# A change to a kernel

A Trainium2 kernel in raw Bass. Each change is traced through the code before it is run; then its result is given, and at the end why.

## The inputs

From the reference program:

~~~python
kernel_name = 'mk_gnn_resnorm_d2_gnn_r8_d9c200'
~~~

The reference program's inputs, by name, type and shape:

~~~text
x: float32 [1250, 768]
src: int32 [40000]
dst: int32 [40000]
L0_gnn_norm_g: float32 [768]
L0_gnn_norm_b: float32 [768]
L0_gnn_W1: float32 [768, 768]
L0_gnn_a_src1: float32 [4, 192]
L0_gnn_a_dst1: float32 [4, 192]
L0_gnn_b1: float32 [768]
L0_gnn_W2: float32 [768, 192]
L0_gnn_a_src2: float32 [2, 96]
L0_gnn_a_dst2: float32 [2, 96]
L0_gnn_b2: float32 [192]
L0_gnn_Wu: float32 [960, 768]
L0_gnn_bu: float32 [768]
L1_gnn_W1: float32 [768, 768]
L1_gnn_b1: float32 [768]
L1_gnn_W2: float32 [768, 768]
L1_gnn_b2: float32 [768]
~~~

## The kernel

This version passes the check below. Parts that the changes do not touch are left out, as marked.

~~~python
import numpy as np
from contextlib import ExitStack
import concourse.bass as bass
from concourse import mybir
F32, BF16 = mybir.dt.float32, mybir.dt.bfloat16
F16, F32R = mybir.dt.float16, mybir.dt.float32r
I32, U32, U16, I16 = mybir.dt.int32, mybir.dt.uint32, mybir.dt.uint16, mybir.dt.int16
ALU, ACT, AX = mybir.AluOpType, mybir.ActivationFunctionType, mybir.AxisListType
P = 128
N, E, D = 1250, 40000, 768
T = -(-N // P)
NP = T * P
NR = N - (T - 1) * P
KD = D // P
H1, C1 = 4, 192
H2, C2 = 2, 96
O2 = H2 * C2
# ... lines 18 to 26 stand in the diff
USHIFT = UC.bit_length() - 1
PR = UC // 2
assert T * NP < 2 ** 15
UN = -(-CH // UC)
# ... lines 31 to 39 stand in the diff
NYB = 3
EXACT = 4096
EPS = 1e-5
# ... lines 43 to 47 left out
PIECES = [(0, 512), (512, 1024), (1024, NP)]
# ... lines 49 to 52 left out
BIG = 1e6
# ... lines 54 to 62 left out
def build(nc, t_in, out):
    ctx = ExitStack()
    with ctx:
        base = -(-nc.sbuf_base // 64) * 64
        def at(name, shape, dt, offset):
            return nc.alloc_sbuf_tensor_at(name, shape, dt, offset=base + offset)
        R_X = 0
        R_CT = R_X + T * D * 4
        R_MASK = R_CT + T * NP * 2
        R_SPARE = R_MASK + T * NP * 2
        R_G = R_MASK + T * D * 4
        R_BIG = R_G + T * H1 * (C1 + 1) * 4
        R_WP = R_BIG + T * NP * 4
        R_T1 = R_WP + KD * H1 * GW * 4
        R_SM = R_T1 + 15616
        END = nc.sbuf_usable_end - base
        xs = at("xs", [P, T, D], F32, R_X)
        ct = at("ct", [P, T, NP], U16, R_CT)
        ylo_a = at("ylo_a", [P, YA, D], F32R, R_CT)
        ylo_b = at("ylo_b", [P, T - YA, D], F32R, R_T1)
        edges = at("edges", [P, EG, 2, P], I32, R_MASK)
        shi = at("shi", [P, EG, P], I32, R_MASK + 3072)
        slo = at("slo", [P, EG, P], I32, R_MASK + 4608)
# ... lines 86 to 95 stand in the diff
        b1cols = at("b1cols", [HC, NJ, P], F32, R_CT)
        xh0 = at("xh0", [P, D], F32, R_CT + NJ * P * 4)
        mask = at("mask", [P, T, NP], BF16, R_MASK)
        gw1 = at("gw1", [P, KD, D], F32, R_MASK)
        gw1lo = at("gw1lo", [P, KD, D], F32R, R_MASK)
        gw1hi_a = at("gw1hi_a", [P, GA, D], F32R, R_MASK + KD * D * 4)
        gw2hi = at("gw2hi", [P, KD, D], F32R, R_MASK)
        sloT = at("sloT", [P, EC // 2, 2], BF16, R_SPARE + 128)
        keyT = at("keyT", [P, EC // 2, 2], I16, R_SPARE + 128 + 640)
        key = at("key", [P, 2, EC // 2, 2], I16, R_SPARE + 128 + 1920)
        iota = at("iota", [P, P, 2], BF16, R_SPARE + 128 + 3200)
        scrap = at("scrap", [P, NP], BF16, R_SPARE + 128)
# ... lines 108 to 115 left out
        xTd = at("xTd", [P, 2, KD, P], F32, R_T1)
        wux = at("wux", [P, KD, D], F32, R_BIG)
        w1T = at("w1T", [HC, NJ, D], F32, R_BIG + KD * D * 4)
        ctmp = at("ctmp", [P, 2, T, P], F32, R_BIG + 18432)
# ... lines 120 to 127 stand in the diff
        ssB_c = at("ssB_c", [P, NP], F32, R_BIG + (NA - 1) * NP * 4)
        uB = at("uB", [P, 2, 2, NP], F32, R_BIG + NA * NP * 4)
        ctr = at("ctr", [P, T, NP], F32R, R_BIG)
        ct32 = at("ct32", [P, T, NP], F32, R_BIG)
# ... lines 132 to 134 left out
        b2b = at("b2b", [P, O2], F32, R_T1 + 7776)
        a2b = at("a2b", [P, 2, O2], F32, R_T1 + 8544)
        ssB_a = at("ssB_a", [P, H1 - 1, NP], F32, R_WP)
        ssB_d = at("ssB_d", [P, NP], F32, R_G)
        scrap1 = at("scrap1", [P, NP], BF16, R_WP + 15360)
        scrap1b = at("scrap1b", [P, NP], BF16, R_T1 + 7680)
        scrap2b = at("scrap2b", [P, NP], BF16, R_G + 14400)
        uRow = at("uRow", [VR, P], F32R, R_T1 + 12800)
        uLine = at("uLine", [2 * T, P], F32, R_T1 + 12800)
        wuohi = at("wuohi", [P, H2, D], F32R, R_WP + H2 * D * 4)
        wuolo = at("wuolo", [P, H2, D], F32R, R_WP)
        o2Thi = at("o2Thi", [P, 2, H2, P], F32R, R_T1 + 9216)
        o2Tlo = at("o2Tlo", [P, 2, H2, P], F32R, R_T1 + 11264)
# ... lines 148 to 161 stand in the diff
        hpre = at("hpre", [P, 2, HALF], F32, R_T1 + 9216)
        ybuf = at("ybuf", [P, NYB, D], F32, R_T1 + 6144)
        cur = [R_SM]
        def small(name, shape, dt):
            size = int(np.prod(shape[1:])) * (2 if dt in (BF16, F16, I16, U16) else 4)
            o = cur[0]
            cur[0] += -(-size // 32) * 32
            assert cur[0] <= END, (name, cur[0], END)
            return at(name, shape, dt, o)
        identf = small("identf", [P, P], F32)
# ... lines 172 to 187 stand in the diff
        stats = small("stats", [P, T, 2, 6], F32)
        mv = small("mv", [P, T, 2], F32)
        sd = small("sd", [P, T], F32)
        rstd = small("rstd", [P, T], F32)
        epsc = small("epsc", [P, 1], F32)
        farc = small("farc", [P, 1], F32)
        nmr = small("nmr", [P, T], F32)
        ssrc = small("ssrc", [P, H1, T], F32)
        sdst = small("sdst", [P, H1, T], F32)
        s08 = small("s08", [P, H1, T], F32)
        svec = small("svec", [P, VR], F32R)
        uvecs = small("uvecs", [P, VR], F32R)
        sel = small("sel", [VR, H1 * T], F32R)
        mx = small("mx", [P, H1, T], F32)
        zz = small("zz", [P, T], F32)
        em = small("em", [P, T], F32)
# ... lines 204 to 212 left out
        ps = ctx.enter_context(nc.psum_tensor("ps", [P, 8, 512], F32))
# ... lines 214 to 216 left out
        const_a = sem("const_a")
# ... lines 218 to 225 left out
        v_own = sem("v_own")
# ... lines 227 to 230 left out
        base_ps = sem("base_ps")
# ... lines 232 to 240 left out
        unit_ready, unit_used = sem("unit_ready"), sem("unit_used")
        extra_ready, extra_used = sem("extra_ready"), sem("extra_used")
        win_ps, win_out = sem("win_ps"), sem("win_out")
        ct_out = sem("ct_out")
        wu_plus = sem("wu_plus")
        vkeys_set = sem("vkeys_set")
# ... lines 247 to 272 left out
        u_dram = nc.dram_tensor("u_dram", (H1, 2 * NP), F32).ap()
        u_written, u_in = sem("u_written"), sem("u_in")
        def chain(eng, own):
            count = [0]
            def step(ins):
                count[0] += 1
# ... lines 279 to 293 stand in the diff
            return gw1hi_a[:, c, c0:c1] if c < GA else gw1hi_b[:, c - GA, c0:c1]
        def u_pieces(hp):
            return SRC1 if hp == 0 else SRC2 + 6 + 6 * (hp - H1)
# ... lines 297 to 302 left out
        def a_place(f, k):
            c0, c1 = PIECES[k]
            first = 256 if (f, k) == (1, 2) else 0
            return ps[:, A_BANKS[f][k], first:first + c1 - c0]
# ... lines 307 to 320 left out
        def wide_counts(eng):
            eng.wait_ge(wide_ready, 1)
            return nc.values_load(wide[0:1, 0:1], engines=(eng.engine,), min_val=0, max_val=1,
                                  skip_runtime_bounds_check_because="the result of a comparison")
        block = ctx.enter_context(nc.Block())
        @block.sync
        def _(sp):
# ... lines 328 to 336 left out
            for k, a in enumerate((t_in["src"], t_in["dst"])):
                sp.dma_start(edges[:, 0:EG - 1, k, :], a[0:(EG - 1) * P * P].rearrange("(g r e) -> r g e", g=EG - 1, e=P)).then_inc(edges_in, 16)
                sp.dma_start(edges[0:full, EG - 1, k, :], a[(EG - 1) * P * P:(EG - 1) * P * P + full * P].rearrange("(r e) -> r e", e=P)).then_inc(edges_in, 16)
                sp.dma_start(edges[full:full + 1, EG - 1, k, 0:E % P], a[E - E % P:E].rearrange("(r e) -> r e", r=1)).then_inc(edges_in, 16)
# ... lines 341 to 347 left out
            sp.dma_start(rngrow[0:1, :], rngi[:, :]).then_inc(rng_row_in, 16)
            for hp in range(1, H1):
# ... lines 350 to 354 left out
                sp.dma_start(uB[:, hp % 2, :, :].rearrange("p a n -> p (a n)"), u_dram[hp:hp + 1, :].to_broadcast([P, 2 * NP])).then_inc(u_in, 16)
                if hp == 1:
                    sp.wait_ge(mx_done, H1 * T)
                    sp.dma_start(b2b[:, :], t_in["L0_gnn_b2"].rearrange("(a n) -> a n", a=1).to_broadcast([P, O2])).then_inc(l2_in, 16)
                    for k, nm in enumerate(("L0_gnn_a_src2", "L0_gnn_a_dst2")):
                        sp.dma_start(a2b[:, k, :], t_in[nm].rearrange("(a h) c -> a (h c)", a=1).to_broadcast([P, O2])).then_inc(l2_in, 16)
# ... lines 361 to 365 left out
            sp.dma_start(uB[:, (H1 + 1) % 2, :, :].rearrange("p a n -> p (a n)"), u_dram[0:1, :].to_broadcast([P, 2 * NP])).then_inc(u_in, 16)
# ... lines 367 to 372 left out
            sp.dma_start(gb1b[:, :], t_in["L1_gnn_b1"].rearrange("(a n) -> a n", a=1).to_broadcast([P, D])).then_inc(gcn_in, 16)
            sp.dma_start(gb2b[:, :], t_in["L1_gnn_b2"].rearrange("(a n) -> a n", a=1).to_broadcast([P, D])).then_inc(gcn_in, 16)
# ... lines 375 to 383 left out
        def _(pool):
            step = chain(pool, pool_own)
            pool.memset(edges[:, EG - 1, :, :], -1).then_inc(pad_set, 1)
# ... lines 387 to 389 left out
            io = dict(allow_small_or_imprecise_dtypes=True)
            for m in (identf, identb):
                step(pool.memset(m[:, :], 0.0))
                step(pool.affine_select(out=m[:, :], in_=m[:, :], compare_op=ALU.not_equal, fill=1.0, base=0, pattern=[[-1, P]], channel_multiplier=1))
# ... lines 394 to 411 stand in the diff
                    block_k = wu[:, k, k * P:(k + 1) * P]
                    pool.tensor_tensor(block_k, block_k, identf[:, :], ALU.add).then_inc(wu_plus, 1)
# ... lines 414 to 417 left out
            pool.tensor_tensor(wuolo[0:HC, 0, :], wuo[0:HC, 0, :], wuohi[0:HC, 0, :].bitcast(F32), ALU.subtract).then_inc(wuo_lo, 1)
            pool.wait_ge(wuo_lo, 1)
            pool.tensor_tensor(wuolo[0:HC + 1, 1, :], wuo[0:HC + 1, 1, :], wuohi[0:HC + 1, 1, :].bitcast(F32), ALU.subtract).then_inc(wuo_lo, 1)
        @block.vector
        def _(v):
            step = chain(v, v_own)
            S, Dn = edges[:, :, 0, :], edges[:, :, 1, :]
            v.wait_ge(const_a, 1)
            v.wait_ge(edges_in, 96)
            v.tensor_scalar(shi[:, :, :], S, 7, None, ALU.arith_shift_right)
            v.tensor_scalar(slo[:, :, :], S, P - 1, None, ALU.bitwise_and)
            v.tensor_reduce(dminmax[:, 0, :], Dn, AX.X, ALU.max)
            step(v.tensor_reduce(dminmax[:, 1, :], Dn.bitcast(U32), AX.X, ALU.min))
            v.scalar_tensor_tensor(shir[:, :, :], shi[:, :, :], float(NP), Dn, ALU.mult, ALU.add)
            v.tensor_copy(slor[:, :, :], slo[:, :, :])
            for k in range(2):
                for gi in range(EG):
                    last = v.tensor_scalar(diag[:, k, gi * P:(gi + 1) * P], identf[:, :], dminmax[:, k, gi:gi + 1], None, ALU.mult)
            last.then_inc(diag_ready, 1)
# ... lines 437 to 458 stand in the diff
                    for k in range(2):
                        last = v.bn_stats(stats[:, q, k, :], xs[:, q, k * HALF:(k + 1) * HALF])
# ... lines 461 to 465 left out
            def scales(q0, q1):
# ... lines 467 to 470 left out
                v.scalar_tensor_tensor(nmr[:, q0:q1], mv[:, q0:q1, 0:1].rearrange("p t a -> p (t a)"), -1.0, rstd[:, q0:q1], ALU.mult, ALU.mult).then_inc(rstd_ready, 1)
# ... lines 472 to 477 left out
            def maximum(h, q, done):
                if done > 1:
                    v.wait_ge(mx_done, done - 1)
# ... lines 481 to 517 stand in the diff
                        scales(*pair(q))
                    if q == 0 and w == 1:
                        v.wait_ge(cst_ps, 1)
# ... lines 521 to 523 left out
                if last:
                    v.wait_ge(dn_out, 2 * T + 2)
                    a4 = ssrc[:, :, :].rearrange("p h t -> p (h t)")
# ... lines 527 to 539 stand in the diff
            def vstep(ins):
                n_own[0] += 1
                ins.then_inc(v_own, 1)
                v.wait_ge(v_own, n_own[0])
            def give_u(hp):
# ... lines 545 to 549 left out
                vstep(v.tensor_tensor(zz[:, :], mx[:, h, :], sdst[:, h, :], ALU.add))
                vstep(v.scalar_tensor_tensor(em[:, :], zz[:, :], SLOPE, zz[:, :], ALU.mult, ALU.max))
                v.tensor_tensor(uvec[:, 0, :], sdst[:, h, :], em[:, :], ALU.subtract)
                last = v.scalar_tensor_tensor(uvec[:, 1, :], sdst[:, h, :], SLOPE, em[:, :], ALU.mult, ALU.subtract)
# ... lines 554 to 560 left out
                v.tensor_tensor(uvecs[:, VLO:VLO + 2 * T], u, uvecs[:, 0:2 * T].bitcast(F32), ALU.subtract).then_inc(vec_ready, 1)
# ... lines 562 to 573 left out
            v.tensor_reduce(degmax[:, :], deg[:, :], AX.X, ALU.max).then_inc(dmax_ready, 1)
# ... lines 575 to 579 left out
            v.tensor_scalar(wide[0:1, 0:1], zz[0:1, 0:1], float(EXACT), None, ALU.is_gt).then_inc(wide_ready, 1)
            v.wait_ge(sq_ready, 1)
            vstep(v.reciprocal(dinv[:, :], sqd[:, :]))
            v.tensor_tensor(dinv2[:, :], dinv[:, :], dinv[:, :], ALU.mult).then_inc(dinv_ready, 1)
            v.wait_ge(ct_out, T + 2)
            def mult(hp, q):
# ... lines 586 to 588 left out
                v.scalar_tensor_tensor(a, a, HUGE, ct[:, q, 0:N], ALU.min, ALU.mult).then_inc(att_ready, 1)
            def collect(hp):
                wid = (C1 if hp < H1 else C2) + 1
                for b in range(5):
# ... lines 593 to 598 left out
                    for t in range(2):
                        q = 2 * b + t
                        if hp < H1:
                            o = h2x[:, q, :, 0:C2]
                            add = b1w2b[:, :].rearrange("p (o n) -> p o n", o=H2) if hp == 0 else o
                            src = acc[:, t, 0:C1].rearrange("p (o n) -> p o n", o=H2)
                        else:
                            k = hp - H1
                            o = out2[:, q, k * C2:(k + 1) * C2]
                            add = b2b[:, k * C2:(k + 1) * C2]
                            src = acc[:, t, 0:C2]
                        last = v.scalar_tensor_tensor(o, src, rden[:, q:q + 1], add, ALU.mult, ALU.add)
                    last.then_inc(acc_out, 1)
            def head(hp, nxt, before):
# ... lines 613 to 617 left out
                for q in range(T):
# ... lines 619 to 624 left out
                    v.scalar_tensor_tensor(att[:, att_place(n), 0:N], uB[:, hp % 2, 1, 0:N], s08[:, h, q:q + 1], uB[:, hp % 2, 0, 0:N],
                                           ALU.add, ALU.max).then_inc(att_pre, 1)
# ... lines 627 to 651 left out
            v.tensor_tensor(svec[:, VLO:VLO + H2 * T], a2, svec[:, 0:H2 * T].bitcast(F32), ALU.subtract).then_inc(vec_ready, 1)
# ... lines 653 to 664 left out
            def first_weight_low(c0, c1):
                for c in range(c0, c1):
                    v.wait_ge(gw1_hi, c + 1)
                    v.tensor_tensor(gw1lo[:, c, :], gw1[:, c, :], gw1hi(c, 0, D).bitcast(F32), ALU.subtract).then_inc(gw1_lo, 1)
            def half_stats(q, x, k):
                return v.bn_stats(stats[:, q, k, :], x[:, k * HALF:(k + 1) * HALF])
            def norm_tail(q, x, var_sem, sd_sem, dst, done):
# ... lines 672 to 674 left out
                v.tensor_scalar(dst, x, mv[:, q, 0:1], rstd[:, q:q + 1], ALU.subtract, ALU.mult).then_inc(done, 1)
            v.wait_ge(att_used, (H1 + H2) * T)
            def messages(y):
                steps = n_own[0]
                def o2t_low(q):
                    v.wait_ge(o2t_out, q + 1)
                    v.tensor_tensor(o2Tlo[0:HC, q % 2, :, :], ps[0:HC, 5, 0:2 * P].rearrange("p (o n) -> p o n", o=2),
                                    o2Thi[0:HC, q % 2, :, :].bitcast(F32), ALU.subtract).then_inc(o2tlo_out, 1)
                def residual(q):
                    for k in range(2):
# ... lines 685 to 688 left out
                        v.tensor_tensor(xo, ps[:, k, 0:HALF], xo, ALU.add).then_inc(o_out, 1)
# ... lines 690 to 695 left out
                def normalised(q):
                    v.wait_ge(xsd_ready, q + 1)
                    vstep(v.reciprocal(rstd[:, q:q + 1], sd[:, q:q + 1]))
                    v.tensor_scalar(xs[:, q, :], xs[:, q, :], mv[:, q, 0:1], rstd[:, q:q + 1], ALU.subtract, ALU.mult).then_inc(x1_ready, 1)
                def message_low(q):
# ... lines 701 to 703 left out
                    v.scalar_tensor_tensor(ylo(q, 0, D), xs[:, q, :], dinv[:, q:q + 1], y(q, 0, D), ALU.mult, ALU.subtract).then_inc(zlo_out, 1)
                def sums_low(f, place, hi_out, done):
                    for k in range(3):
                        v.wait_ge(hi_out, 3 * f + k + 1)
                        c0, c1 = PIECES[k]
                        v.tensor_tensor(lo_rows(k, f), place(f, k).rearrange("p (t n) -> p t n", n=P),
                                        yhi[:, c0 // P:c1 // P, f * P:(f + 1) * P].bitcast(F32), ALU.subtract).then_inc(done, 1)
# ... lines 711 to 730 left out
                def hidden_low(n):
                    q, k = n // 2, n % 2
                    v.wait_ge(h_out, n + 1)
                    v.scalar_tensor_tensor(ylo(q, k * HALF, (k + 1) * HALF), hpre[:, n % 2, :], dinv[:, q:q + 1],
                                           y(q, k * HALF, (k + 1) * HALF), ALU.mult, ALU.subtract).then_inc(hlo_out, 1)
                for n in range(2 * T):
# ... lines 737 to 740 left out
                    v.scalar_tensor_tensor(hpre[:, n % 2, :], ps[:, H_RING[n % 4], 0:HALF], dinv[:, q:q + 1], gb1b[:, k * HALF:(k + 1) * HALF],
                                           ALU.mult, ALU.add).then_inc(h_pre, 1)
# ... lines 743 to 745 left out
                for f in range(KD):
                    sums_low(f, b_place, bhi_out, blo_out)
                    if f == 1:
                        for c in range(KD):
                            v.wait_ge(gw2_hi, c + 1)
                            v.tensor_tensor(gw2lo[:, c, :], gw2[:, c, :], gw2hi[:, c, :].bitcast(F32), ALU.subtract).then_inc(gw2_lo, 1)
# ... lines 752 to 762 left out
            for q in range(T):
                if q >= NYB:
                    v.wait_ge(stored[q % NYB], 16 * (q // NYB))
                for k in range(2):
                    v.wait_ge(f_ps, 2 * q + k + 1)
                    v.scalar_tensor_tensor(ybuf[:, q % NYB, k * HALF:(k + 1) * HALF], ps[:, F_RING[(2 * q + k) % 4], 0:HALF], dinv[:, q:q + 1],
                                           xs[:, q, k * HALF:(k + 1) * HALF], ALU.mult, ALU.add).then_inc(f_out, 1)
# ... lines 770 to 774 left out
        def _(a):
            def copy(dst, src, done, **kw):
                a.activation(dst, src, ACT.Copy, **kw).then_inc(done, 1)
# ... lines 778 to 793 left out
            def transposed(q, dst):
                for k in range(2):
                    a.wait_ge(tp_ps, 2 * q + k + 1)
                    for c in range(3):
                        kk = 3 * k + c
                        step = a.activation(dst[:, kk, :], ps[:, 4 + k, c * P:(c + 1) * P], ACT.Identity,
                                            bias=gcol[:, KD + kk:KD + kk + 1], scale=gcol[:, kk:kk + 1])
                    step.then_inc(tp_out, 1)
# ... lines 802 to 815 left out
            def counts_out(q):
                for k, (c0, c1) in enumerate(PIECES):
                    a.wait_ge(cp_ps, 3 * q + k + 1)
                    a.activation(mask[:, bass.ds(q, 1), c0:c1], ps[:, 4 + k, 0:c1 - c0].rearrange("p (a n) -> p a n", a=1), ACT.Relu, bias=farc[:, 0:1], scale=-FAR)
                    a.activation(ps[:, 4 + k, 0:c1 - c0], ps[:, 4 + k, 0:c1 - c0], ACT.Copy,
                                 accum_out=degp[:, bass.ds(q, 1), k:k + 1]).then_inc(cp_deg, 1)
            def x_out(i, w):
                a.wait_ge(dn_ps, 2 * T + 2 * i + w + 1)
                copy(xs[:, i, w * HALF:(w + 1) * HALF], ps[:, 2 + w, 0:HALF], x_added)
            def row_copy(k, rows):
                a.wait_ge(row_ps, k + 1)
                copy(rows[:, :], ps[0:VR, 5, 0:P], row_out)
            def source_piece(n):
                a.wait_ge(bc_ps, n + 1)
                c0, c1 = PIECES[n % 3]
                copy(src_row(n // 3)[:, c0:c1], ps[:, 4 + n % 4, 0:c1 - c0], bc_out)
# ... lines 832 to 838 stand in the diff
                h0 = 2 * k
                psv = ps[:, 2 + k, 0:2 * GW].rearrange("p (h n) -> p h n", h=2)
                a.activation(g[:, q, h0:h0 + 2, 0:C1], psv[:, :, 0:C1], ACT.Copy)
                a.activation(ssrc[:, h0:h0 + 2, q:q + 1], psv[:, :, C1:C1 + 1], ACT.Copy)
                copy(sdst[:, h0:h0 + 2, q:q + 1], psv[:, :, C1 + 1:C1 + 2], dn_out)
# ... lines 844 to 863 stand in the diff
                        row_copy(0, sRow1)
                if not last:
                    counts_done(q, r)
# ... lines 867 to 870 left out
            def pieces_out(n, dsts, m0, m1):
                for m in range(m0, m1):
                    a.wait_ge(bc_ps, n + m + 1)
                    copy(dsts[m], ps[:, 6 + m % 2, 0:dsts[m].shape[1]], bc_out)
# ... lines 875 to 884 left out
            def head(hp, nxt):
                h = hp if hp < H1 else hp - H1
                for q in range(T):
# ... lines 888 to 891 left out
                    if nxt is not None and q == AHEAD:
                        a.wait_ge(row_ps, 2 + nxt)
                        if nxt > 1:
                            a.wait_ge(u_written, 16 * (nxt - 1))
# ... lines 896 to 968 left out
            def messages(counts, ydst):
# ... lines 970 to 989 left out
                done = 2
# ... lines 991 to 1031 left out
        def _(t):
            def mm(o, lhsT, rhs, start, stop, **kw):
                return t.matmul(o, lhsT, rhs, start=start, stop=stop, **kw)
            t.sem_inc(unit_used, RING)
            t.sem_inc(extra_used, 2)
            t.sem_inc(win_ps, 2)
            t.sem_inc(win_out, 2)
# ... lines 1039 to 1056 left out
            t.wait_ge(const_a, 1)
            t.wait_ge(diag_ready, 1)
            for gi in range(EG):
# ... lines 1060 to 1066 stand in the diff
            def normal_transposes(q, place):
                t.wait_ge(xh_ready, q + 1)
                for k in range(2):
                    for c in range(3):
                        kk = 3 * k + c
                        step = t.transpose(ps[:, 4 + k, c * P:(c + 1) * P], place[:, kk * P:(kk + 1) * P], identf[:, :])
                    step.then_inc(tp_ps, 1)
            t.wait_ge(bcols_set, 1)
            for k in range(KD):
# ... lines 1076 to 1082 stand in the diff
                        t.wait_ge(wp_out, n - 3)
                    for h in (2 * hh, 2 * hh + 1):
                        for j in (2 * h, 2 * h + 1):
                            last = mm(ps[:, n % 4, (h % 2) * GW:(h % 2 + 1) * GW], w1T[:, j, k * P:(k + 1) * P], w2x[:, j, :],
# ... lines 1087 to 1091 left out
            t.wait_ge(bcols_set, 2)
            for j in range(NJ):
                last = mm(ps[:, 6, 0:O2], b1cols[:, j, :], w2x[:, j, 0:O2], j == 0, j == NJ - 1)
# ... lines 1095 to 1124 stand in the diff
                    last.then_inc(cp_ps, 1)
            def source_rows(n0, n1):
                for n in range(n0, n1):
# ... lines 1128 to 1130 left out
                    for c in range(c0 // P, c1 // P):
                        row = hp * T + c
                        last = mm(ps[:, 4 + n % 4, c * P - c0:(c + 1) * P - c0], sel[:, row:row + 1].to_broadcast([VR, P]), sRow1[:, :], True, True)
                    last.then_inc(bc_ps, 1)
            def tile(q, r, behind, last, limits):
                if q > 0:
                    t.wait_ge(cp_deg, 3 * q + 1)
# ... lines 1138 to 1145 stand in the diff
                        t.transpose(ps[0:VR, 5, 0:P], svec[:, :].bitcast(F32), identf[:, :]).then_inc(row_ps, 1)
                    if not last or w < 2:
                        k = w if last else w // 2
# ... lines 1149 to 1152 left out
                        for c in cs:
                            step = mm(ps[:, 2 + k, 0:2 * GW], xT0[:, c, :] if q == 0 else xT[:, r, c, :], wp[:, c, 2 * k:2 * k + 2, :], c == 0, c == KD - 1, skip_group_check=True)
                        if cs[-1] == KD - 1:
                            step.then_inc(dn_ps, 1)
                    if w == 0 and behind:
# ... lines 1158 to 1164 stand in the diff
                if q == X2:
                    t.wait_ge(acc_out, 5 * (H1 - 1))
                for k in range(2):
# ... lines 1168 to 1173 left out
            def x_wu_half(q, k, bank):
# ... lines 1175 to 1178 left out
                for c in range(KD):
                    last = mm(ps[:, bank, 0:HALF], x_t[:, q % 2, c, :], wu[:, c, k * HALF:(k + 1) * HALF], c == 0, c == KD - 1)
# ... lines 1181 to 1202 left out
            def head(hp, nxt):
                wid = (C1 if hp < H1 else C2) + 1
                h = hp if hp < H1 else hp - H1
                for q in range(T):
                    n = hp * T + q
                    t.wait_ge(att_ready, n + 1)
                    for dt_ in range(T):
                        b, half = dt_ // 2, dt_ % 2
# ... lines 1211 to 1225 left out
                    if nxt is not None and q == 1:
                        t.wait_ge(vec_ready, 2 + nxt)
                        t.wait_ge(row_out, 1 + nxt)
# ... lines 1229 to 1278 left out
            def split_product(bank, stat, mov, c, done):
# ... lines 1280 to 1282 left out
                if c == KD - 1:
                    last.then_inc(done, 1)
# ... lines 1285 to 1304 left out
            def first_layer(counts, parts):
                def sums(f, q):
                    for n, part in enumerate(parts):
                        t.wait_ge((zhi_out, zlo_out)[n], q + 1)
                        final = q == T - 1 and n == len(parts) - 1
                        for k, (c0, c1) in enumerate(PIECES):
                            if q == 0 and n == 0:
                                t.wait_ge(alo_out, freed(A_BANKS, 3 * f + k, A_BANKS[f][k]) if f >= 2 else 0)
                            last = mm(a_place(f, k), part(q, f * P, (f + 1) * P), counts[:, q, c0:c1], q == 0 and n == 0 and (f, k) != (1, 2), final,
                                      skip_group_check=True)
# ... lines 1315 to 1345 left out
                for n in range(2 * T):
# ... lines 1347 to 1351 left out
                    for c in range(KD):
                        if n == 0 or c == KD - 1:
                            t.wait_ge(alo_out, 3 * c + 1 + next(m for m, (_, c1) in enumerate(PIECES) if q * P < c1))
                        split_product(ps[:, H_RING[n % 4], 0:HALF], (yhi[:, q, c * P:(c + 1) * P], ylo(q, c * P, (c + 1) * P)),
                                      (gw1hi(c, k * HALF, (k + 1) * HALF), gw1lo[:, c, k * HALF:(k + 1) * HALF]), c, h_ps)
            def second_layer(counts, parts):
# ... lines 1358 to 1370 left out
                for n in range(2 * T):
# ... lines 1372 to 1376 left out
                    for c in range(KD):
                        if n == 0 or c == KD - 1:
                            t.wait_ge(blo_out, 3 * c + 1 + next(m for m, (_, c1) in enumerate(PIECES) if q * P < c1))
# ... lines 1380 to 1383 left out
                second_layer(counts, parts)
            with t.If(is_wide > 0):
                gcn(ct32, [lambda q, c0, c1: y32[:, q, c0:c1]])
            with t.Else():
                gcn(ctr, [lambda q, c0, c1: yhi[:, q, c0:c1], ylo])
V0 = 11
_INS = ["x", "src", "dst", "L0_gnn_norm_g", "L0_gnn_norm_b", "L0_gnn_W1", "L0_gnn_a_src1", "L0_gnn_a_dst1", "L0_gnn_b1",
        "L0_gnn_W2", "L0_gnn_a_src2", "L0_gnn_a_dst2", "L0_gnn_b2", "L0_gnn_Wu", "L0_gnn_bu", "L1_gnn_W1", "L1_gnn_b1",
        "L1_gnn_W2", "L1_gnn_b2"]
def kernel(**inputs):
    import numpy as _np
# ... lines 1395 to 1406 left out
~~~

## The check

Each version is built for the chip and then run in the instruction-level simulator with its race detector on. The run must end, and the outputs must be finite and agree with the reference within bounds. A version can fail by a data race, a semaphore race, a deadlock, NaN or inf, wrong values, a read of memory that it has not written, or a refusal by the build. The simulator fills memory that was never written with NaN and refuses most reads of bytes that still belong to an earlier tile.

## Change 1, to the kernel above

~~~diff
--- before.py
+++ after.py
@@ -18,9 +18,12 @@
 HC = 96
 NJ = D // HC
 GW = C1 + 2
-W = 32
+W = 16
 NW = NP // W
-WPT = P // W
+SUB = 2
+GR = SUB * W
+NG = NP // GR
+GPT = P // GR
 WC = T * W
 CH = -(-E // P)
 UC = 2
@@ -31,9 +34,8 @@
 EC = 320
 assert UN * UC <= EC
 EG = -(-CH // P)
-RING = 4
-UW = 4
-assert WPT * UW % RING == 0
+RING = 3
+UW = 3
 HALF = D // 2
 YA = 8
 GA = 4
@@ -86,10 +88,10 @@
         shir = at("shir", [P, EG, P], F32, R_MASK + 6144)
         slor = at("slor", [P, EG, P], F32, R_MASK + 7680)
         diag = at("diag", [P, 2, EG * P], F32, R_MASK + 9216)
-        cand = at("cand", [NW, 2, EG * P], F32, R_MASK + 12288)
-        chunkno = at("chunkno", [NW, EG * P], F32, R_MASK + 15360)
+        cand = at("cand", [NG, 2, SUB, EG * P], F32, R_MASK + 18688)
+        chunkno = at("chunkno", [NG, EG * P], F32, R_MASK + 15360)
         ones = at("ones", [P, P], F32, R_MASK + 16896)
-        tri = at("tri", [NW, NW], F32, R_MASK + 17408)
+        tri = at("tri", [NG, NG], F32, R_MASK + 17408)
         grows = at("grows", [2 * KD, P], F32, R_MASK + 17664)
         arows = at("arows", [3 * NJ, HC], F32, R_MASK + 18176)
         xT0 = at("xT0", [P, KD, P], F32, R_MASK)
@@ -120,8 +122,8 @@
         xT = at("xT", [P, 2, KD, P], F32, R_BIG + 28672)
         xh = at("xh", [P, 2, D], F32, R_BIG + 34816)
         ssB_b = at("ssB_b", [P, NP], F32, R_SPARE)
-        ohd_c = at("ohd_c", [P, PR, WC, 2], BF16, R_BIG + 46080)
-        ohs_d = at("ohs_d", [P, PR, P, 2], BF16, R_BIG + 48640)
+        hots_b = at("hots_b", [P, UW, P, 2], BF16, R_BIG + 46080)
+        hotd_b = at("hotd_b", [P, UW, WC, 2], BF16, R_BIG + 47616)
         degp = at("degp", [P, T, 3], F32, R_BIG + 49664)
         sRow1 = at("sRow1", [VR, P], F32R, R_BIG + 49792)
         att = at("att", [P, NA, NP], F32, R_BIG)
@@ -148,14 +150,13 @@
         gw1hi_b = at("gw1hi_b", [P, KD - GA, D], F32R, R_WP + 2 * H2 * D * 4)
         gw2 = at("gw2", [P, KD, D], F32, R_WP)
         gw2lo = at("gw2lo", [P, KD, D], F32R, R_WP)
-        ohs_abc = at("ohs_abc", [P, 3, PR, P, 2], BF16, R_T1)
-        xohs = at("xohs", [P, 2, PR, P, 2], BF16, R_T1 + 3072)
-        ohd_ab = at("ohd_ab", [P, 2, PR, WC, 2], BF16, R_T1 + 5120)
-        xohd = at("xohd", [P, 2, PR, WC, 2], BF16, R_T1 + 10240)
-        ohd_d = at("ohd_d", [P, PR, WC, 2], BF16, R_MASK + (T - 1) * NP * 2)
-        vkey1 = at("vkey1", [P, WC, 2], I16, R_T1 + 7680)
-        vkey2 = at("vkey2", [P, WC, 2], I16, R_T1 + 8960)
-        vkey3 = at("vkey3", [P, WC, 2], I16, R_T1 + 1536)
+        hots_a = at("hots_a", [P, 2, UW, P, 2], BF16, R_T1)
+        hotd_a = at("hotd_a", [P, 2, UW, WC, 2], BF16, R_T1 + 3072)
+        xohs = at("xohs", [P, 2, P, 2], BF16, R_T1 + 6912)
+        xohd = at("xohd", [P, 2, WC, 2], BF16, R_T1 + 7936)
+        vkey1 = at("vkey1", [P, SUB, WC, 2], I16, R_T1 + 9216)
+        vkey2 = at("vkey2", [P, SUB, WC, 2], I16, R_T1 + 10496)
+        vkey3 = at("vkey3", [P, SUB, WC, 2], I16, R_T1 + 11776)
         sRow = at("sRow", [VR, P], F32R, R_T1 + 12288)
         h2x = at("h2x", [P, T, H2, C2 + 1], F32, R_T1)
         gb1b = at("gb1b", [P, D], F32, R_T1 + 6144)
@@ -172,16 +173,18 @@
         identb = small("identb", [P, P], BF16)
         gb2b_end = cur[0] + D * 4
         gb2b = at("gb2b", [P, D], F32, cur[0])
-        vkey = small("vkey", [P, WC, 2], I16)
-        wcol = small("wcol", [P, NW], F32)
+        vkey = small("vkey", [P, SUB, WC, 2], I16)
+        wcol = small("wcol", [P, T], F32)
         dminmax = small("dminmax", [P, 2, EG], F32)
-        wlim = small("wlim", [NW, 2], F32)
-        lohi = small("lohi", [NW, 2], F32)
-        lohic = small("lohic", [NW, 2], I32)
-        lohiu = small("lohiu", [NW, 2], I32)
-        rng = small("rng", [NW, 4], F32)
-        rngi = small("rngi", [NW, 4], U16)
-        rngrow = small("rngrow", [1, NW * 4], U16)
+        wlim = small("wlim", [NG, SUB, 2], F32)
+        lohi = small("lohi", [NG, 2, SUB], F32)
+        lohic = small("lohic", [NG, 2, SUB], I32)
+        lohiu = small("lohiu", [NG, 2, SUB], I32)
+        over = small("over", [NG, 2, SUB], F32)
+        rng = small("rng", [NG, 5], F32)
+        rngn = small("rngn", [NG, 1], F32)
+        rngi = small("rngi", [NG, 5], U16)
+        rngrow = small("rngrow", [1, NG * 5], U16)
         cur[0] = max(cur[0], gb2b_end)
         gcol = small("gcol", [P, 2 * KD], F32)
         acol = small("acol", [HC, NJ], F32)
@@ -279,15 +282,17 @@
                 ins.then_inc(own, 1)
                 eng.wait_ge(own, count[0])
             return step
-        def window_range(eng, w, *which):
-            lim = {0: (0, NW * UN - 1), 1: (1, NW * UN), 2: (0, UN - UW - 1)}
-            return [nc.values_load(rngrow[0:1, bass.ds(4 * w + k, 1)], engines=(eng.engine,), min_val=lim[k][0],
+        def group_range(eng, gr, *which):
+            lim = {0: (0, NW * UN - 1), 1: (1, NW * UN), 2: (0, UN - UW - 1), 3: (0, UN - UW - 1), 4: (0, NW * UN)}
+            return [nc.values_load(rngrow[0:1, bass.ds(5 * gr + k, 1)], engines=(eng.engine,), min_val=lim[k][0],
                                    max_val=lim[k][1], skip_runtime_bounds_check_because="clamped when the ranges are made")
                     for k in which]
+        def second_half(eng, n, middle):
+            return nc.s_assert_within(eng.snap((n + 2 ** 14 - middle) >> 14), 0, 1, skip_runtime_bounds_check_because="both numbers are below 2 ** 14")
         def ring_src(slot):
-            return ohs_abc[:, slot, :, :, :] if slot < 3 else ohs_d[:, :, :, :]
+            return hots_a[:, slot, :, :, :] if slot < 2 else hots_b[:, :, :, :]
         def ring_dst(slot):
-            return ohd_ab[:, slot, :, :, :] if slot < 2 else ohd_c[:, :, :, :] if slot == 2 else ohd_d[:, :, :, :]
+            return hotd_a[:, slot, :, :, :] if slot < 2 else hotd_b[:, :, :, :]
         def ylo(q, c0, c1):
             return ylo_a[:, q, c0:c1] if q < YA else ylo_b[:, q - YA, c0:c1]
         def gw1hi(c, c0, c1):
@@ -394,18 +399,20 @@
                 if m is identf:
                     pool.sem_inc(ident_ready, 1)
             step(pool.memset(tri[:, :], 1.0))
-            step(pool.affine_select(out=tri[:, :], in_=tri[:, :], compare_op=ALU.is_gt, fill=0.0, base=0, pattern=[[1, NW]], channel_multiplier=-1))
+            step(pool.affine_select(out=tri[:, :], in_=tri[:, :], compare_op=ALU.is_gt, fill=0.0, base=0, pattern=[[1, NG]], channel_multiplier=-1))
             step(pool.iota(chunkno[:, :], pattern=[[1, EG * P]], base=0, channel_multiplier=0, **io))
-            step(pool.iota(wlim[:, :], pattern=[[W - 1, 2]], base=0, channel_multiplier=W, **io))
+            step(pool.iota(wlim[:, :, :], pattern=[[W, SUB], [W - 1, 2]], base=0, channel_multiplier=GR, **io))
             step(pool.memset(ones[:, :], 1.0))
             step(pool.memset(epsc[:, :], EPS))
             step(pool.memset(farc[:, :], FAR))
-            step(pool.iota(vkey[:, :, :], pattern=[[NP, T], [1, W], [0, 2]], base=0, channel_multiplier=0, **io))
+            step(pool.iota(vkey[:, 0, :, :], pattern=[[NP, T], [1, W], [0, 2]], base=0, channel_multiplier=0, **io))
+            step(pool.iota(vkey[:, 1, :, :], pattern=[[NP, T], [1, W], [0, 2]], base=W, channel_multiplier=0, **io))
             step(pool.iota(iota[:, :, :], pattern=[[1, P], [0, 2]], base=0, channel_multiplier=0, **io))
-            pool.iota(wcol[:, :], pattern=[[W, NW]], base=0, channel_multiplier=0, **io).then_inc(const_a, 1)
+            pool.iota(wcol[:, :], pattern=[[P, T]], base=0, channel_multiplier=0, **io).then_inc(const_a, 1)
             pool.wait_ge(const_a, 1)
             for w, table in enumerate((vkey1, vkey2, vkey3)):
-                pool.iota(table[:, :, :], pattern=[[NP, T], [1, W], [0, 2]], base=W * (w + 1), channel_multiplier=0, **io).then_inc(vkeys_set, 1)
+                for s in range(SUB):
+                    pool.iota(table[:, s, :, :], pattern=[[NP, T], [1, W], [0, 2]], base=GR * (w + 1) + W * s, channel_multiplier=0, **io).then_inc(vkeys_set, 1)
             for wu, loaded in ((wux, wux_in), (wux2, wux2_in)):
                 pool.wait_ge(loaded, 16)
                 for k in range(KD):
@@ -437,22 +444,30 @@
             v.wait_ge(keys_t, 1)
             v.tensor_copy(keyT[:, :, :].rearrange("p a c -> p (a c)"), ps[:, 4, 0:EC])
             v.tensor_copy(sloT[:, :, :].rearrange("p a c -> p (a c)"), ps[:, 5, 0:EC]).then_inc(keys_out, 1)
-            v.tensor_scalar(cand[:, 0, :], ps[0:NW, 6, 0:EG * P], wlim[:, 0:1], BIG, ALU.is_lt, ALU.mult)
-            step(v.tensor_scalar(cand[:, 1, :], ps[0:NW, 7, 0:EG * P], wlim[:, 1:2], -BIG, ALU.is_gt, ALU.mult))
-            v.tensor_tensor(cand[:, 0, :], cand[:, 0, :], chunkno[:, :], ALU.add)
-            step(v.tensor_tensor(cand[:, 1, :], cand[:, 1, :], chunkno[:, :], ALU.add))
-            v.tensor_reduce(lohi[:, 0:1], cand[:, 0, :], AX.X, ALU.min)
-            step(v.tensor_reduce(lohi[:, 1:2], cand[:, 1, :], AX.X, ALU.max))
-            v.tensor_scalar(lohic[:, 0:1], lohi[:, 0:1], float((UN - UW - 1) * UC), None, ALU.min)
-            step(v.tensor_scalar(lohic[:, 1:2], lohi[:, 1:2], float(UC), None, ALU.add))
-            step(v.tensor_scalar(lohiu[:, :], lohic[:, :], USHIFT, None, ALU.arith_shift_right))
-            step(v.tensor_copy(rng[:, 2:4], lohiu[:, :]))
-            step(v.scalar_tensor_tensor(rng[:, 3:4], rng[:, 2:3], float(UW + 1), rng[:, 3:4], ALU.add, ALU.max))
-            step(v.scalar_tensor_tensor(rng[:, 3:4], rng[:, 3:4], -float(UW), rng[:, 2:3], ALU.add, ALU.subtract))
+            for k, (op, far) in enumerate(((ALU.is_lt, BIG), (ALU.is_gt, -BIG))):
+                for s in range(SUB):
+                    last = v.tensor_scalar(cand[:, k, s, :], ps[0:NG, 6 + k, 0:EG * P], wlim[:, s, k:k + 1], far, op, ALU.mult)
+            step(last)
+            numbers = chunkno[:, None, :].to_broadcast([NG, SUB, EG * P])
+            for k in range(2):
+                last = v.tensor_tensor(cand[:, k, :, :], cand[:, k, :, :], numbers, ALU.add)
+            step(last)
+            v.tensor_reduce(lohi[:, 0, :], cand[:, 0, :, :], AX.X, ALU.min)
+            step(v.tensor_reduce(lohi[:, 1, :], cand[:, 1, :, :], AX.X, ALU.max))
+            v.tensor_scalar(lohic[:, 0, :], lohi[:, 0, :], float((UN - UW - 1) * UC), None, ALU.min)
+            step(v.tensor_scalar(lohic[:, 1, :], lohi[:, 1, :], float(UC), None, ALU.add))
+            step(v.tensor_scalar(lohiu[:, :, :], lohic[:, :, :], USHIFT, None, ALU.arith_shift_right))
+            step(v.tensor_copy(over[:, :, :], lohiu[:, :, :]))
+            v.tensor_copy(rng[:, 2:4], over[:, 0, :])
+            step(v.scalar_tensor_tensor(over[:, 1, :], over[:, 0, :], float(UW), over[:, 1, :], ALU.add, ALU.max))
+            step(v.scalar_tensor_tensor(over[:, 1, :], over[:, 1, :], -float(UW), over[:, 0, :], ALU.add, ALU.subtract))
+            step(v.tensor_tensor(rngn[:, :], over[:, 1, 0:1], over[:, 1, 1:2], ALU.add))
+            step(v.tensor_scalar(rngn[:, :], rngn[:, :], 1.0, None, ALU.max))
             v.sem_inc(cnt_ready, 1)
             v.wait_ge(base_ps, 1)
-            step(v.tensor_copy(rng[:, 0:1], ps[0:NW, 4, 0:1]))
-            step(v.tensor_tensor(rng[:, 1:2], rng[:, 0:1], rng[:, 3:4], ALU.add))
+            step(v.tensor_copy(rng[:, 0:1], ps[0:NG, 4, 0:1]))
+            v.tensor_tensor(rng[:, 4:5], rng[:, 0:1], over[:, 1, 0:1], ALU.add)
+            step(v.tensor_tensor(rng[:, 1:2], rng[:, 0:1], rngn[:, :], ALU.add))
             v.tensor_copy(rngi[:, :], rng[:, :]).then_inc(rng_ready, 1)
             def moments(q0, q1):
                 for q in range(q0, q1):
@@ -481,37 +496,35 @@
                 place = ((scrap1, scrap1b) if h < H1 else (scrap, scrap2b))[done % 2]
                 v.tensor_tensor_reduce(out=place[:, 0:N], in0=src_row(h)[:, 0:N], in1=mask[:, q, 0:N], scale=1.0, scalar=-FAR,
                                        op0=ALU.subtract, op1=ALU.max, accum_out=mx[:, h % H1, q:q + 1]).then_inc(mx_done, 1)
-            def one_hots(p0, src_hot, dst_hot, vk, kv, done):
-                v.tensor_tensor(src_hot, iota[:, None, :, :].to_broadcast([P, PR, P, 2]), sloT[:, bass.ds(p0, PR), None, :].to_broadcast([P, PR, P, 2]), ALU.is_equal)
-                v.tensor_tensor(dst_hot, vk[:, None, :, :].to_broadcast([P, PR, WC, 2]), kv[:, bass.ds(p0, PR), None, :].to_broadcast([P, PR, WC, 2]), ALU.is_equal).then_inc(done, 1)
-            def window(q, r, w, limits):
-                win = WPT * q + w
-                first, end, unit0 = limits
+            def one_hots(p0, pairs, src_hot, dst_hot, vk, kv, done):
+                v.tensor_tensor(src_hot, iota[:, None, :, :].to_broadcast([P, pairs, P, 2]), sloT[:, bass.ds(p0, pairs), None, :].to_broadcast([P, pairs, P, 2]), ALU.is_equal)
+                v.tensor_tensor(dst_hot, vk.to_broadcast([P, pairs, WC, 2]), kv[:, bass.ds(p0, pairs), None, :].to_broadcast([P, pairs, WC, 2]), ALU.is_equal).then_inc(done, 1)
+            def group(q, r, w, limits):
+                gr = GPT * q + w
+                first, end, unit_a, unit_b, middle = limits
                 vk, kv = (vkey, vkey1, vkey2, vkey3)[w], key[:, r, :, :]
                 nxt = [end]
-                for j in range(UW):
-                    slot = (UW * w + j) % RING
-                    v.wait_ge(unit_used, UW * win + j + 1)
-                    p0 = nc.s_assert_within(v.snap((unit0 + j) * PR), 0, (UN - 1) * PR,
-                                            skip_runtime_bounds_check_because="the first unit was clamped")
-                    one_hots(p0, ring_src(slot), ring_dst(slot), vk, kv, unit_ready)
-                    if win + 1 < NW and j < 2:
-                        nxt += window_range(v, win + 1, j + 1)
+                for s, unit in enumerate((unit_a, unit_b)):
+                    win = SUB * gr + s
+                    v.wait_ge(unit_used, win + 1)
+                    one_hots(unit, UW, ring_src(win % RING), ring_dst(win % RING), vk[:, s:s + 1, :, :], kv, unit_ready)
+                    if gr + 1 < NG:
+                        nxt += group_range(v, gr + 1, *((1, 2), (3, 4))[s])
                 with v.Fori(first, end) as n:
-                    p0 = nc.s_assert_within(v.snap((unit0 + UW + n - first) * PR), 0, (UN - 1) * PR,
+                    half = second_half(v, n, middle)
+                    p0 = nc.s_assert_within(v.snap(n + (unit_a + UW - first) + half * (unit_b - unit_a + first - middle)), 0, UN - 1,
                                             skip_runtime_bounds_check_because="the range was clamped to the units")
                     place = v.snap(n % 2)
                     v.wait_ge(extra_used, n + 1)
-                    one_hots(p0, xohs[:, bass.ds(place, 1), :, :, :].rearrange("p a b v c -> p (a b) v c"), xohd[:, bass.ds(place, 1), :, :, :].rearrange("p a b v c -> p (a b) v c"),
-                             vk, kv, extra_ready)
+                    one_hots(p0, 1, xohs[:, bass.ds(place, 1), :, :], xohd[:, bass.ds(place, 1), :, :], vk[:, bass.ds(half, 1), :, :], kv, extra_ready)
                 return nxt
             def tile_key(q):
-                v.tensor_scalar(key[:, q % 2, :, :].rearrange("p a c -> p (a c)"), keyT[:, :, :].rearrange("p a c -> p (a c)"), wcol[:, WPT * q:WPT * q + 1], None,
+                v.tensor_scalar(key[:, q % 2, :, :].rearrange("p a c -> p (a c)"), keyT[:, :, :].rearrange("p a c -> p (a c)"), wcol[:, q:q + 1], None,
                                 ALU.subtract).then_inc(v_own, 1)
             def tile(q, r, behind, last, limits):
                 v.wait_ge(v_own, V0 + q + 1)
                 for w in range(3):
-                    limits = window(q, r, w, limits)
+                    limits = group(q, r, w, limits)
                     if q < T // 2 and w == 0:
                         moments(*pair(q))
                     if q < T // 2 and w == 2:
@@ -527,13 +540,13 @@
                     v.tensor_copy(svec[:, 0:H1 * T], a4).then_inc(svec_hi, 1)
                     v.wait_ge(svec_hi, 1)
                     v.tensor_tensor(svec[:, VLO:VLO + H1 * T], a4, svec[:, 0:H1 * T].bitcast(F32), ALU.subtract).then_inc(vec_ready, 1)
-                return window(q, r, 3, limits)
+                return group(q, r, 3, limits)
             v.memset(svec[:, :].bitcast(F32), 0.0)
             v.memset(uvecs[:, :].bitcast(F32), 0.0)
             v.tensor_tensor(sel[:, :], identf[0:VR, 0:H1 * T], identf[0:VR, VLO:VR], ALU.add)
-            v.wait_ge(vkeys_set, WPT - 1)
+            v.wait_ge(vkeys_set, SUB * (GPT - 1))
             tile_key(0)
-            limits = window_range(v, 0, 0, 1, 2)
+            limits = group_range(v, 0, 0, 1, 2, 3, 4)
             for q in range(T):
                 limits = tile(q, q % 2, q > 0, q == T - 1, limits)
             n_own = [V0 + T]
@@ -832,7 +845,7 @@
             def fixed_place(q, r):
                 a.activation(xh[:, r, :], xs[:, bass.ds(q, 1), :], ACT.Identity, bias=nmr[:, bass.ds(q, 1)], scale=rstd[:, bass.ds(q, 1)]).then_inc(xh_ready, 1)
             def counts_done(q, r):
-                a.wait_ge(win_out, WPT * q + WPT + 2)
+                a.wait_ge(win_out, GPT * q + GPT + 2)
                 copy(ct[:, :, bass.ds(q * P, P)], ctmp[:, r, :, :], ct_out)
             def dense_out(q, k):
                 a.wait_ge(dn_ps, 2 * q + k + 1)
@@ -844,20 +857,20 @@
             def tile(q, r, behind, last):
                 if q > 0:
                     transposed(q, xT[:, r, :, :])
-                for w in range(WPT):
+                for w in range(GPT):
                     if q < T // 2 and w == 1:
                         deviations(2 * q + 1, min(2 * q + 3, T))
-                    if w == WPT - 1 and not last:
+                    if w == GPT - 1 and not last:
                         a.wait_ge(rstd_ready, q // 2 + 2)
                         fixed_place(q + 1, 1 - r)
                     if last and 0 < w < 3:
                         dense_out(q, w - 1)
                     elif not last and w == 2:
                         dense_out(q, 0)
-                    a.wait_ge(win_ps, WPT * q + w + 1 + 2)
+                    a.wait_ge(win_ps, GPT * q + w + 1 + 2)
                     if w == 0:
                         a.wait_ge(ct_out, q + 1)
-                    copy(ctmp[:, r, :, w * W:(w + 1) * W], ps[:, w % 2, 0:WC].rearrange("p (a b) -> p a b", b=W), win_out)
+                    copy(ctmp[:, r, :, w * GR:(w + 1) * GR].rearrange("p a (s b) -> p s a b", s=SUB), ps[:, w % 2, 0:SUB * WC].rearrange("p (s a b) -> p s a b", s=SUB, b=W), win_out)
                     if w == 0 and behind:
                         counts_out(q - 1)
                     if w == 2 and last:
@@ -1060,7 +1073,7 @@
                 t.transpose(ps[:, 4, gi * P:(gi + 1) * P], shir[:, gi, :], identf[:, :])
                 t.transpose(ps[:, 5, gi * P:(gi + 1) * P], slor[:, gi, :], identf[:, :])
             for k in range(2):
-                last = mm(ps[0:NW, 6 + k, 0:EG * P], ones[:, 0:NW], diag[:, k, :], True, True)
+                last = mm(ps[0:NG, 6 + k, 0:EG * P], ones[:, 0:NG], diag[:, k, :], True, True)
             last.then_inc(keys_t, 1)
             t.wait_ge(vec_out, 1)
             t.wait_ge(w2_in, 16)
@@ -1076,7 +1089,7 @@
                 if k == 2:
                     t.wait_ge(keys_out, 1)
                     t.wait_ge(cnt_ready, 1)
-                    mm(ps[0:NW, 4, 0:1], tri[:, :], rng[:, 3:4], True, True).then_inc(base_ps, 1)
+                    mm(ps[0:NG, 4, 0:1], tri[:, :], rngn[:, :], True, True).then_inc(base_ps, 1)
                 for hh in range(2):
                     n = 2 * k + hh
                     if n >= 4:
@@ -1095,30 +1108,32 @@
             last.then_inc(cst_ps, 1)
             t.wait_ge(wp_out, 2 * KD)
             t.wait_ge(rng_row_in, 16)
-            def edge_window(q, w, limits):
-                win = WPT * q + w
-                first, end = limits
+            def edge_group(q, w, limits):
+                gr = GPT * q + w
+                first, end, middle = limits
                 nxt = [end]
-                bank = ps[:, w % 2, 0:WC]
-                t.wait_ge(win_out, win + 1)
-                for j in range(UW):
-                    slot = (UW * w + j) % RING
-                    t.wait_ge(unit_ready, UW * win + j + 1)
-                    for c in range(UC):
-                        last = mm(bank, ring_src(slot)[:, c // 2, :, c % 2], ring_dst(slot)[:, c // 2, :, c % 2], j == 0 and c == 0, False, skip_group_check=True)
+                t.wait_ge(win_out, gr + 1)
+                for s in range(SUB):
+                    win = SUB * gr + s
+                    src, dst = ring_src(win % RING), ring_dst(win % RING)
+                    t.wait_ge(unit_ready, win + 1)
+                    for c in range(UW * UC):
+                        last = mm(ps[:, w % 2, s * WC:(s + 1) * WC], src[:, c // 2, :, c % 2], dst[:, c // 2, :, c % 2], s == 0 and c == 0, False, skip_group_check=True)
                     last.then_inc(unit_used, 1)
-                    if win + 1 < NW and j == 1:
-                        nxt += window_range(t, win + 1, 1)
+                    if gr + 1 < NG:
+                        nxt += group_range(t, gr + 1, (1, 4)[s])
                 with t.Fori(first, end) as n:
+                    half = second_half(t, n, middle)
                     place = t.snap(n % 2)
                     t.wait_ge(extra_ready, n + 1)
                     for c in range(UC):
-                        last = mm(bank, xohs[:, bass.ds(place, 1), c // 2, :, c % 2], xohd[:, bass.ds(place, 1), c // 2, :, c % 2], False, c == UC - 1, skip_group_check=True)
+                        last = mm(ps[:, w % 2, bass.ds(half * WC, WC)], xohs[:, bass.ds(place, 1), :, c], xohd[:, bass.ds(place, 1), :, c], False, False, skip_group_check=True)
                     last.then_inc(extra_used, 1)
-                mm(ps[:, w % 2, bass.ds(q * W, W)], identb[:, :], identb[:, w * W:(w + 1) * W], False, True, skip_group_check=True).then_inc(win_ps, 1)
+                own = ps[:, w % 2, 0:SUB * WC].rearrange("p (s a b) -> p s a b", s=SUB, b=W)[:, :, q:q + 1, :]
+                mm(own, identb[:, :], identb[:, w * GR:(w + 1) * GR], False, True, skip_group_check=True).then_inc(win_ps, 1)
                 return nxt
             def count_transposes(q, r):
-                t.wait_ge(win_out, WPT * q + WPT + 2)
+                t.wait_ge(win_out, GPT * q + GPT + 2)
                 for k, (c0, c1) in enumerate(PIECES):
                     for c in range(c0 // P, c1 // P):
                         last = t.transpose(ps[:, 4 + k, c * P - c0:(c + 1) * P - c0], ctmp[:, r, c, :], identf[:, :])
@@ -1138,8 +1153,8 @@
                     normal_transposes(q, xh[:, r, :])
                 if q == 1:
                     t.wait_ge(cst_out, 1)
-                for w in range(WPT):
-                    limits = edge_window(q, w, limits)
+                for w in range(GPT):
+                    limits = edge_group(q, w, limits)
                     if w == 2 and last:
                         t.wait_ge(vec_ready, 1)
                         t.wait_ge(cp_deg, 3 * q + 4)
@@ -1158,7 +1173,7 @@
                         t.wait_ge(tp_out, 2 * q + 2)
                         count_transposes(q - 1, 1 - r)
                 return limits
-            limits = window_range(t, 0, 0, 1)
+            limits = group_range(t, 0, 0, 1, 4)
             for q in range(T):
                 limits = tile(q, q % 2, q > 0, q == T - 1, limits)
             def x_transposes(q):
~~~

### Trace

1. The diff in order.
 - Constants: `W` 32→16, so `NW` = 80; new `SUB = 2`, `GR = 32`, `NG = 40`, `GPT = 4`; `WC = 160`; `RING` and `UW` 4→3.
 - SBUF: `cand` reshaped and moved, `chunkno` and `tri` now sized by `NG`; `hots_a/b` and `hotd_a/b` replace the `ohs`/`ohd` buffers; `xohs`, `xohd` and `vkey1..3` move inside R_T1; `vkey`, `wcol`, `wlim`, `lohi`, `lohic`, `lohiu`, `over`, `rng`, `rngn`, `rngi`, `rngrow` resized or added.
 - Helpers: `group_range`, `second_half`, `ring_src`, `ring_dst`.
 - Pool: iotas for `wlim`, `vkey`, `wcol`, and six vkey table writes.
 - Vector: the range computation, `one_hots`, `group`, `tile_key`, `tile`, and the `vkeys_set` wait.
 - Scalar: `counts_done`, and the `ctmp` copy from `ps[:, w % 2, 0:320]`.
 - Tensor: NG-row matmuls, `edge_group`, waits by `GPT`.

2. New ring space. `hots_a` takes 2·3·128·2·2 = 3072 B, `hotd_a` 2·3·160·2·2 = 3840 B, ending at 6912, where `xohs` starts. `xohs` takes 1024 (ends 7936) and `xohd` 1280 (ends 9216). The vkey tables take 1280 each, ending at 13056. In R_BIG, `hots_b` spans 46080–47616 and `hotd_b` 47616–49536, below `degp` at 49664. These do not overlap each other.

3. `sRow` at R_T1+12288 now lies over `vkey3` (11776–13056), and `scrap1b` at 7680–10240 lies over `xohs`, `xohd` and `vkey1`. Is any of them written while the old bytes are read? The last-tile row copy uses `sRow1`, which is elsewhere. The callers of `maximum` and the first write of `sRow` are in left-out lines, so this stays undecided.

4. `cand` is [40, 2, 2, 384] fp32 = 6144 B at R_MASK+18688, ending at 24832, below R_SPARE (R_MASK+25600). `arows` ends at 18176+384 = 18560. `chunkno` takes 1536 from 15360 and ends at `ones`, 16896. No clash.

5. PSUM in a group: the bank holds 320 columns. The start flag is set only for `s == 0 and c == 0`. The Trainium skill says in its PSUM page that such a matmul clears the bits of the whole bank, and that later matmuls without it overwrite where bits are clear. Window 1's first matmul therefore overwrites columns 160–319 and its next ones add. The identity product adds 2·16 = 32 columns at tile `q`. This is sound.

6. Ring counts. `unit_used` starts at 3. For window 0 the vector engine waits 1, window 1 waits 2, window 2 waits 3, window 3 waits 4, which needs the tensor engine to finish window 0, the prior user of slot 0. For window 79 the wait is 80 = 3 + 77, so windows 0–76 are done, and 76 % 3 = 1 = 79 % 3. The ring closes. `vkeys_set` reaches 6 and the wait is 2·3 = 6.

7. Extras. `over[:, 1]` becomes max(lo+3, hi) − 3 − lo, at least 0. When both are 0, `rngn` is 1, `middle = first`, `half` = (16384) >> 14 = 1, and `p0 = unit_b + 3` ≤ 156. That unit holds no edge of the window, so nothing is counted twice. With n < middle, the sum is below 16384 and `half` = 0. The indices hold.

8. The vector engine's own semaphore. `step` is `ins.then_inc(own, 1)` followed by `eng.wait_ge(own, count[0])`. Later code uses a fixed constant: `v.wait_ge(v_own, V0 + q + 1)` with `V0 = 11`, and `n_own = [V0 + T]`. Old count of `step` calls: `dminmax` 1; second `cand` compare 2; `cand` add 3; `lohi` 4; `lohic` 5; `lohiu` 6; `rng` copy 7; two `scalar_tensor_tensor` 8 and 9; `rng[:, 0:1]` 10; `rng[:, 1:2]` 11. This agrees with V0.

9. New count: `dminmax` 1; compares 2; adds 3; `lohi` 4; `lohic` 5; `lohiu` 6; `over` copy 7; two `scalar_tensor_tensor` 8 and 9; `rngn` add 10; `rngn` max 11; `rng[:, 0:1]` 12; `rng[:, 1:2]` 13. The value is 13, while `V0 = 11` stands untouched by any hunk.

10. Does the mismatch matter at tile 0? `tile_key(0)` raises `v_own` from 13 to 14 and carries no wait of its own. `tile(0, ...)` waits for 11+0+1 = 12, which held before `tile_key(0)` was issued. Then `one_hots` reads `kv = key[:, 0, :, :]` in its second `tensor_tensor`. The `unit_used` wait of 1 is met by the initial 3, so it orders nothing. `vkeys_set` is waited before `tile_key(0)`. No printed wait lies between the write and the read of `key`.

11. Could the in-order vector queue close it? The Trainium skill says under VectorE that the DRAIN does not make a same-engine read-after-write safe without a semaphore, though one intervening operation removed the stale read on silicon. The first `tensor_tensor` of `one_hots` is such an operation, so real bytes might come out right; as an ordering, nothing holds it.

12. Later places. After ten `tile_key` calls `v_own` is 23, but `n_own` starts at 21. The first `vstep` raises it to 24 and waits for 22, already met. In `give_u`, `vstep(... zz ...)` is followed at once by an instruction reading `zz` into `em`, then `uvec` from `em`. Each wait is two behind, so adjacent read-after-write pairs have no order. That is the exact case the skill reports as stale. `reciprocal(dinv)` followed by `dinv2` is another. The waits are too low rather than too high, so nothing hangs from this.

13. Weighing. The ring, bank and index arithmetic close. The certain fault on every schedule is `V0 = 11` against 13 steps: first the unguarded `key` write and read at tile 0, later every `vstep` pair. With the race detector on, an unordered access pair is the forecast, met before any output is compared. Wrong values would be the second possibility, if the detector accepted queue order. The overlap in step 3 is undecided and ranks below.

Verdict before the run: it fails with a data race (chance of passing: 4 in 100).

### Result

The version failed with a data race.

~~~text
RaceCondition: Single-core race (core 0)
READ(key_75) without proper synchronization with prior op WRITE(key_75) which is DVE instruction #44, but this READ is only synchronized with DVE instructions through #39.
Prior Instruction I-393 : DVE TensorScalarPtr wait:S[vkeys_set]>=6 out=[dt.int16@key_75_set:[[640, 128], [1, 320]]] in=[dt.int16@keyT_74_set:[[320, 128], [1, 320]], dt.float32@wcol_137_set:[[10, 128], [1, 1]]] op0=AluOpType.subtract reverse0=False op1=AluOpType.bypass reverse1=False apply_transpose=False is_tensor_scalar_addr=False is_scalar_tensor_tensor=False is_tensor_tensor_scan=False negate_second_output=False  update:S[v_own]++1
Current Instruction I-418 : DVE TensorTensor out=[dt.bfloat16@hotd_a_122_set:[[1920, 128], [1, 960]]] in=[dt.int16@vkey_136_set:[[640, 128], [0, 3], [1, 320]], dt.int16@key_75_set:R[DVE_tmp_419][[640, 128], [2, 3], [0, 160], [1, 2]]] op=AluOpType.is_equal  update:S[unit_ready]++1
~~~

## Trying a fix

Steps 8 to 10 found it. The message's write, I-393, is `tile_key(0)`, DVE #44; its read, I-418, fills `hotd_a`. Waiting for 12 cannot cover the increment to 14, so `V0` must be 13, which also mends `n_own` and the `vstep` pairs.

~~~diff
--- before.py
+++ after.py
@@ -1402,5 +1402,5 @@
             with t.Else():
                 gcn(ctr, [lambda q, c0, c1: yhi[:, q, c0:c1], ylo])
-V0 = 11
+V0 = 13
 _INS = ["x", "src", "dst", "L0_gnn_norm_g", "L0_gnn_norm_b", "L0_gnn_W1", "L0_gnn_a_src1", "L0_gnn_a_dst1", "L0_gnn_b1",
         "L0_gnn_W2", "L0_gnn_a_src2", "L0_gnn_a_dst2", "L0_gnn_b2", "L0_gnn_Wu", "L0_gnn_bu", "L1_gnn_W1", "L1_gnn_b1",
~~~

With `V0 = 13`, tile 0 waits for 14, reached only when `tile_key(0)` completes; later tiles wait for 15 onward, and `n_own` starts at 23, the true count. No wait exceeds its increments, so no deadlock follows from this. No byte of memory moves. The remaining risk is a second fault hidden behind the first, such as the overlap of `sRow` and `vkey3`, whose ordering rests on left-out lines. A pass is likely. Chance of passing: 90 in 100.

The patched version passed the check.

The pass confirms that waiting for 14 orders the `key` pair, and that nothing behind it fails the check; the patched version was not run on a chip. It cures the fault and gives up no part of the change. That "No wait exceeds its increments" rested on left-out callers of `tile_key`; the run ended without a deadlock. The `vstep` pairs, mended through `n_own`, were not tested alone. The printed code shows no further place to mend.

## Why change 1 failed

A wait for at least a count orders a write only if the count cannot be reached without that write's own increment or one that is ordered after the write. Before the change, 11 steps plus `tile_key(0)` made 12, exactly the wait. The Trainium skill's VectorE page says why queue order is no substitute: the DRAIN does not make a same-engine read-after-write safe. Adjacent `vstep` pairs such as `dinv` into `dinv2` are likely exposed on a chip (not run).

The trace in hindsight. Steps 8 to 10 decided it, and they hold but for the last sentence of step 10: the waits for `v_own` and `unit_used` do lie between the write and the read, though neither orders them.

Step 12 overstates with "the exact case": the skill measured a `[P,1]` result used as the next scalar operand and a copy of a tile's tail, not these pairs. Step 3 rested on left-out lines; the patched version keeps those addresses and shows no fault there in the simulator.

To carry over. When a change adds or removes calls to a counting helper such as `step`, recount the semaphore against every hard-coded base (here `V0`) that later waits start from, even when that constant stands outside the diff.
